# A change to a kernel

A Trainium2 kernel in raw Bass. Each change is traced through the code before it is run; then its result is given, and at the end why.

## The inputs

From the reference program:

~~~python
kernel_name = 'mk_dlrm_tower_d1_rec_r8_dc2d2c'
~~~

The reference program's inputs, by name, type and shape:

~~~text
r_dense: float32 [512, 128]
ids: int32 [512, 26]
tbl_0: float32 [1250, 128]
tbl_1: float32 [125000, 128]
tbl_2: float32 [1250, 128]
tbl_3: float32 [1250, 128]
tbl_4: float32 [1000, 128]
tbl_5: float32 [1250, 128]
tbl_6: float32 [1250, 128]
tbl_7: float32 [1000, 128]
tbl_8: float32 [1000, 128]
tbl_9: float32 [1250, 128]
tbl_10: float32 [1250, 128]
tbl_11: float32 [1000, 128]
tbl_12: float32 [1000, 128]
tbl_13: float32 [12500, 128]
tbl_14: float32 [1250, 128]
tbl_15: float32 [1000, 128]
tbl_16: float32 [1250, 128]
tbl_17: float32 [1250, 128]
tbl_18: float32 [1250, 128]
tbl_19: float32 [12500, 128]
tbl_20: float32 [1000, 128]
tbl_21: float32 [1000, 128]
tbl_22: float32 [1000, 128]
tbl_23: float32 [12500, 128]
tbl_24: float32 [1250, 128]
tbl_25: float32 [1000, 128]
W_top1: float32 [479, 512]
b_top1: float32 [512]
W_top2: float32 [512, 256]
b_top2: float32 [256]
W_top3: float32 [256, 1]
~~~

## The kernel

This version passes the check below.

~~~python
from contextlib import ExitStack
import concourse.bass as bass
from concourse import mybir
VOCABS = [1250, 125000, 1250, 1250, 1000, 1250, 1250, 1000, 1000, 1250, 1250, 1000, 1000, 12500, 1250, 1000,
          1250, 1250, 1250, 12500, 1000, 1000, 1000, 12500, 1250, 1000]
P = 128
B = 512
F = len(VOCABS)
HOT = [4, 7, 8, 11, 12, 15, 20, 21, 22, 25]
GATHERED = [f for f in range(F) if f not in HOT]
NH, NG = len(HOT), len(GATHERED)
V = F + 1
KH = 8
HP = P
KD = 6
RAW = 4
HALF = 64
TILE = 2 * HALF
TILES = B // TILE
LAST = TILES - 1
HALVES = B // HALF
CHUNKS = B * NG // P
GROUP = 4
GROUPS = CHUNKS // GROUP
QUAD = 32
PER = HALF // 4
RUN = 4
TWICE = range(10, 16)
EXTRA = len(TWICE)
SIZE = V + EXTRA
SLOTS = 5
EARLY = 3
QUAD_FIRST = (0, 5, 17, 22)
SMALL = ((2, 11), (3, 14))
MIDDLE = range(10, 18)
LATE = [first + slot for first in QUAD_FIRST for slot in range(EARLY, SLOTS)]
DENSE = 24
HOT_AT = [v for v in range(V) if v not in MIDDLE and v not in LATE and v != DENSE]
H1, H2 = 512, 256
N1, N2 = H1 // P, H2 // P
BANK = 512
SCALAR_GROUPS = (0, 1, 3, 4, 6, 8, 10, 12, 14)
def emptied_by_scalar(groups):
    return sum(g in SCALAR_GROUPS for g in range(groups))
def program(nc, table, ids_and_base, dense_t, hot_table, hot_ids, w1_pairs, w1_dense, b1, w2, b2, w3, y):
    f32, f32r, i32, u32 = mybir.dt.float32, mybir.dt.float32r, mybir.dt.int32, mybir.dt.uint32
    ALU = mybir.AluOpType
    ACT = mybir.ActivationFunctionType
    with ExitStack() as ctx:
        def sb(name, shape, dt=f32):
            return ctx.enter_context(nc.sbuf_tensor(name, shape, dt))
        def ps(name, shape):
            return ctx.enter_context(nc.psum_tensor(name, shape, f32))
        def sem(name):
            return ctx.enter_context(nc.semaphore(name))
        ids_sb = sb("ids_sb", [P, 2, CHUNKS], i32)
        rows = sb("rows", [P, CHUNKS], i32)
        gathered = sb("gathered", [P, CHUNKS, P])
        ident = sb("ident", [P, P])
        pick = sb("pick", [P, NH], f32r)
        hot_sb = sb("hot_sb", [HP, RAW, KH, P])
        hot_high = sb("hot_high", [HP, 2, KH, P], f32r)
        hot_low = sb("hot_low", [HP, 2, KH, P], f32r)
        hot_ids_sb = sb("hot_ids_sb", [NH, B], i32)
        hot_ids_r = sb("hot_ids_r", [P, B], f32r)
        hot_rows = sb("hot_rows", [HP, KH])
        onehot = sb("onehot", [HP, 2, KH, B], f32r)
        distance = sb("distance", [HP, KH - KD, B])
        dense_sb = sb("dense_sb", [P, B])
        vecs = sb("vecs", [P, B // RUN, SIZE, RUN])
        pairs = sb("pairs", [P, TILES, SLOTS, TILE])
        w1p_sb = sb("w1p_sb", [P, SLOTS, H1])
        w1d_sb = sb("w1d_sb", [P, H1])
        b1_sb = sb("b1_sb", [P, N1])
        w2_sb = sb("w2_sb", [P, N1, H2])
        b2_sb = sb("b2_sb", [P, N2])
        w3_sb = sb("w3_sb", [P, N2])
        h1_sb = sb("h1_sb", [P, N1, TILE])
        h2_sb = sb("h2_sb", [P, N2, TILE])
        y_sb = sb("y_sb", [1, B])
        found = ps("found", [P, 2, BANK])
        turned = ps("turned", [P, 2, BANK])
        early = ps("early", [P, 2, BANK])
        layers = ps("layers", [P, 2, BANK])
        def dots(half):
            bank = (early, found)[half % 4 // 2][:, half % 2, :]
            return bank.rearrange("p (g c) -> p g c", c=QUAD)
        late_dots = early[:, 0, 0:len(LATE) * PER].rearrange("p (q c g) -> p q c g", q=4, g=PER)
        h1_ps = [[layers[:, i // 2, i % 2 * TILE:(i % 2 + 1) * TILE] for i in range(N1)] for t in range(LAST)]
        h1_ps.append([early[:, 1, 0:TILE], layers[:, 0, 0:TILE], layers[:, 1, 0:TILE], layers[:, 0, TILE:2 * TILE]])
        h2_ps = [[layers[:, 1, (2 + o) * TILE:(3 + o) * TILE] for o in range(N2)] for t in range(LAST)]
        h2_ps.append([found[:, o, 0:TILE] for o in range(N2)])
        y_ps = [layers[0:1, 0, 2 * TILE:3 * TILE] for t in range(LAST)] + [turned[0:1, 1, 0:TILE]]
        whole = vecs[:, :, :, :]
        def vec_ap(sample, position, dims):
            start = whole.offset + (sample // RUN * SIZE + EXTRA + position) * RUN + sample % RUN
            return bass.AP(whole.tensor, start, [whole.ap[0]] + dims)
        def rows_of(sample):
            return vec_ap(sample, -EXTRA, [[RUN, QUAD]])
        def all_of(sample):
            return vec_ap(sample, 0, [[RUN, V]])
        def late_of(sample):
            return vec_ap(sample, LATE[0], [[17 * RUN, 2], [5 * RUN, 2], [RUN, 2]])
        def one_vector(position, first, n):
            return vecs[:, first // RUN:(first + n) // RUN, EXTRA + position, :]
        def middle_part(half, position, n):
            return vec_ap(half * HALF, position, [[SIZE * RUN, HALF // RUN], [RUN, n], [1, RUN]])
        def late_part(half, a):
            return vec_ap(half * HALF, LATE[4 * a], [[SIZE * RUN, HALF // RUN], [5 * RUN, 2], [RUN, 2], [1, RUN]])
        def turned_part(group, first, dims, bank=None):
            bank = turned[:, group % 2 if bank is None else bank, first * HALF:BANK]
            return bass.AP(bank.tensor, bank.offset, [bank.ap[0], [RUN, HALF // RUN]] + dims + [[1, RUN]])
        ids_in = sem("ids_in")
        dense_in = sem("dense_in")
        dense_out = sem("dense_out")
        hot_in = [sem(f"hot_in{f}") for f in range(NH)]
        hot_ids_in = sem("hot_ids_in")
        w1d_in = sem("w1d_in")
        w1_in = sem("w1_in")
        w2_in = sem("w2_in")
        small_in = sem("small_in")
        ident_zero = sem("ident_zero")
        ident_ready = sem("ident_ready")
        hot_rows_ready = sem("hot_rows_ready")
        hot_ids_zero = sem("hot_ids_zero")
        late_zero = sem("late_zero")
        rows_ready = sem("rows_ready")
        landed = [sem(f"landed{c}") for c in range(CHUNKS)]
        pick_ready = sem("pick_ready")
        ids_spread = sem("ids_spread")
        high_ready = sem("high_ready")
        low_ready = sem("low_ready")
        onehot_dve = sem("onehot_dve")
        distance_ready = sem("distance_ready")
        onehot_act = sem("onehot_act")
        found_ready = sem("found_ready")
        found_out = sem("found_out")
        rest_ready = sem("rest_ready")
        rest_out = sem("rest_out")
        turned_ready = sem("turned_ready")
        vecs_dve = sem("vecs_dve")
        vecs_act = sem("vecs_act")
        dots_ready = sem("dots_ready")
        late_ready = sem("late_ready")
        base_dve = sem("base_dve")
        base_act = sem("base_act")
        pairs_dve = sem("pairs_dve")
        pairs_act = sem("pairs_act")
        late_dve = sem("late_dve")
        late_act = sem("late_act")
        h1_first = sem("h1_first")
        h1_second = sem("h1_second")
        h1_last = sem("h1_last")
        h1_act = sem("h1_act")
        h1_dve = sem("h1_dve")
        h2_ready = sem("h2_ready")
        h2_act = sem("h2_act")
        h2_dve = sem("h2_dve")
        y_sum = sem("y_sum")
        y_out = sem("y_out")
        stored = sem("stored")
        def empty_turned(copy, group):
            half = group // 2
            if group % 2 == 0:
                copy(middle_part(half, -EXTRA, EXTRA), turned_part(group, 0, [[HALF, EXTRA]]))
                return copy(middle_part(half, MIDDLE[0], len(MIDDLE)), turned_part(group, 0, [[HALF, len(MIDDLE)]]))
            copy(late_part(half, 0), turned_part(group, 0, [[2 * HALF, 2], [HALF, 2]]))
            return copy(late_part(half, 1), turned_part(group, 4, [[2 * HALF, 2], [HALF, 2]]))
        def lift(engine, copy, half, quads, base_done, done):
            tile = half // 2
            src = dots(half)
            n = SLOTS if half < HALVES - 1 else EARLY
            def samples(j):
                at = half % 2 * HALF + j * PER
                return slice(at, at + PER)
            for q in (2, 3, 0, 1):
                for j in quads:
                    cols = src[QUAD * j:QUAD * (j + 1), :, QUAD_FIRST[q]:QUAD_FIRST[q] + n]
                    last = copy(pairs[QUAD * q:QUAD * (q + 1), tile, 0:n, samples(j)], cols.rearrange("p g t -> p t g"))
                if q == 3:
                    last.then_inc(base_done, 1)
            engine.wait_ge(base_done, half + 1)
            for q, first in SMALL:
                for j in quads:
                    cols = src[QUAD * j:QUAD * j + EXTRA, :, first:first + EARLY]
                    last = copy(pairs[QUAD * q:QUAD * q + EXTRA, tile, 0:EARLY, samples(j)],
                                cols.rearrange("p g t -> p t g"))
            last.then_inc(done, 1)
        def lift_late(copy, quads):
            for q in range(4):
                for j in quads:
                    dst = pairs[QUAD * q:QUAD * (q + 1), LAST, EARLY:SLOTS, HALF + j * PER:HALF + (j + 1) * PER]
                    last = copy(dst, late_dots[QUAD * j:QUAD * (j + 1), q, :, :])
            return last
        block = ctx.enter_context(nc.Block())
        @block.sync
        def _(sp):
            sp.dma_start(ids_sb[:, :, :], ids_and_base).then_inc(ids_in, 16)
            for f in range(NH):
                if f >= RAW:
                    sp.wait_ge(low_ready, f - RAW + 1)
                sp.dma_start(hot_sb[:, f % RAW, :, :], hot_table[:, f, :, :]).then_inc(hot_in[f], 16)
                if f == 0:
                    sp.dma_start(dense_sb[:, :], dense_t).then_inc(dense_in, 16)
                    sp.dma_start(w1d_sb[:, :], w1_dense).then_inc(w1d_in, 16)
            sp.dma_start(w1p_sb[:, :, :], w1_pairs).then_inc(w1_in, 16)
            sp.dma_start(b1_sb[:, :], b1).then_inc(small_in, 16)
            sp.dma_start(w2_sb[:, :, :], w2).then_inc(w2_in, 16)
            sp.dma_start(b2_sb[:, :], b2).then_inc(small_in, 16)
            sp.dma_start(w3_sb[:, :], w3).then_inc(small_in, 16)
            sp.wait_ge(y_out, TILES)
            sp.dma_start(y, y_sb[:, :]).then_inc(stored, 16)
            sp.wait_ge(stored, 16)
        @block.gpsimd
        def _(pool):
            nc.gpsimd.memset(ident[:, :], 0.0).then_inc(ident_zero, 1)
            pool.wait_ge(ident_zero, 1)
            nc.gpsimd.affine_select(out=ident[:, :], in_=ident[:, :], compare_op=ALU.not_equal, fill=1.0,
                                    base=0, pattern=[[-1, P]], channel_multiplier=1).then_inc(ident_ready, 1)
            nc.gpsimd.iota(hot_rows[:, :], [[1, KH]], base=0, channel_multiplier=KH,
                           allow_small_or_imprecise_dtypes=True).then_inc(hot_rows_ready, 1)
            pool.wait_ge(rows_ready, 1)
            for c in range(CHUNKS):
                nc.gpsimd.indirect_dma_start(
                    gathered[:, c, :], None, table,
                    bass.IndirectOffsetOnAxis(rows[:, c:c + 1].bitcast(u32), 0),
                ).then_inc(landed[c], 16)
        @block.tensor
        def _(pe):
            def spread_ids(f, bank):
                chosen = pick[:, f:f + 1].to_broadcast([P, HP])
                nc.tensor.matmul(bank, chosen, hot_ids_r[:, :], start=True, stop=True).then_inc(ids_spread, 1)
            def high_part(f, first, n):
                for k in range(KH):
                    if first == 0 and k in (0, KD // 2):
                        pe.wait_ge(onehot_dve, 2 * f + (1 if k == 0 else 2))
                    if first == 0 and k == KD:
                        pe.wait_ge(onehot_act, f + 1)
                    nc.tensor.matmul(found[:, f % 2, first:first + n], hot_high[:, f % 2, k, :],
                                     onehot[:, f % 2, k, first:first + n], start=k == 0, stop=False)
            def low_part(f, first, n):
                for k in range(KH):
                    last = nc.tensor.matmul(found[:, f % 2, first:first + n], hot_low[:, f % 2, k, :],
                                            onehot[:, f % 2, k, first:first + n], start=False, stop=k == KH - 1)
                return last
            def look_up(f, n):
                if f >= 2:
                    pe.wait_ge(found_out, f - 1)
                pe.wait_ge(high_ready, f + 1)
                high_part(f, 0, n)
                if f + 2 < NH:
                    spread_ids(f + 2, early[:, f % 2, :])
                pe.wait_ge(low_ready, f + 1)
                low_part(f, 0, n).then_inc(found_ready, 1)
            def emptied(groups):
                pe.wait_ge(vecs_act, emptied_by_scalar(groups))
                if groups > emptied_by_scalar(groups):
                    pe.wait_ge(vecs_dve, groups - emptied_by_scalar(groups))
            def turn(group):
                if group >= 2:
                    emptied(group - 1)
                for c in range(group * GROUP, (group + 1) * GROUP):
                    pe.wait_ge(landed[c], 16)
                    at = c % GROUP * P
                    last = nc.tensor.transpose(turned[:, group % 2, at:at + P], gathered[:, c, :], ident[:, :])
                last.then_inc(turned_ready, 1)
            def turn_last():
                emptied(GROUPS - 1)
                for c in range(CHUNKS - GROUP, CHUNKS):
                    pe.wait_ge(landed[c], 16)
                    at = c % 2 * P
                    bank = 1 if c < CHUNKS - 2 else 0
                    last = nc.tensor.transpose(turned[:, bank, at:at + P], gathered[:, c, :], ident[:, :])
                    if c == CHUNKS - 3:
                        last.then_inc(turned_ready, 1)
                last.then_inc(turned_ready, 1)
            def dot_products(half, first=0, n=PER):
                if first == 0:
                    emptied(2 * half + 2 if half < HALVES - 1 else 2 * half + 1)
                    if half >= 4:
                        pe.wait_ge(pairs_dve, half - 3)
                        pe.wait_ge(pairs_act, half - 3)
                bank = dots(half)
                for g in range(first, first + n):
                    for j in range(4):
                        s = half * HALF + j * PER + g
                        last = nc.tensor.matmul(bank[QUAD * j:QUAD * (j + 1), g, 0:V], rows_of(s), all_of(s),
                                                start=True, stop=True)
                if first + n == PER:
                    last.then_inc(dots_ready, 1)
            def late_dot_products():
                pe.wait_ge(vecs_act, emptied_by_scalar(GROUPS) + 1)
                pe.wait_ge(vecs_dve, GROUPS - emptied_by_scalar(GROUPS))
                for g in range(PER):
                    for j in range(4):
                        s = (HALVES - 1) * HALF + j * PER + g
                        out = late_dots[QUAD * j:QUAD * (j + 1), :, :, g].rearrange("p q c -> p (q c)")
                        last = nc.tensor.matmul(out, rows_of(s), late_of(s), start=True, stop=True)
                last.then_inc(late_ready, 1)
            def dense_part(t, i, start=True):
                nc.tensor.matmul(h1_ps[t][i], w1d_sb[:, i * P:(i + 1) * P], dense_sb[:, t * TILE:(t + 1) * TILE],
                                 start=start, stop=False, skip_group_check=True)
            def pairs_part(t, i, slots):
                for s in slots:
                    last = nc.tensor.matmul(h1_ps[t][i], w1p_sb[:, s, i * P:(i + 1) * P], pairs[:, t, s, :],
                                            start=False, stop=s == SLOTS - 1, skip_group_check=True)
                return last
            def lifted(halves):
                pe.wait_ge(pairs_dve, halves)
                pe.wait_ge(pairs_act, halves)
            def first_layer(t, i):
                if i == 0:
                    if t:
                        pe.wait_ge(h1_act, t)
                    if t >= 2:
                        pe.wait_ge(y_out, t - 1)
                if i == 2 and t:
                    pe.wait_ge(h2_dve, t)
                if t:
                    dense_part(t, i)
                if i == 0:
                    lifted(2 * t + 2)
                last = pairs_part(t, i, range(SLOTS))
                if i == 1:
                    last.then_inc(h1_first, 1)
                if i == 3:
                    last.then_inc(h1_second, 1)
            def second_part(t, o, i):
                return nc.tensor.matmul(h2_ps[t][o], w2_sb[:, i, o * P:(o + 1) * P], h1_sb[:, i, :],
                                        start=i == 0, stop=i == N1 - 1)
            def second_layer(t):
                pe.wait_ge(h1_act, t + 1)
                pe.wait_ge(h1_dve, t + 1)
                for o in range(N2):
                    for i in range(N1):
                        last = second_part(t, o, i)
                last.then_inc(h2_ready, 1)
            def third_layer(t):
                if t < LAST:
                    pe.wait_ge(h1_act, min(t + 2, LAST))
                else:
                    pe.wait_ge(h2_act, 1)
                if t < LAST:
                    pe.wait_ge(h2_dve, t + 1)
                nc.tensor.matmul(y_ps[t], w3_sb[:, 0:1], h2_sb[:, 0, :], start=True, stop=False)
                if t == LAST:
                    pe.wait_ge(h2_dve, t + 1)
                nc.tensor.matmul(y_ps[t], w3_sb[:, 1:2], h2_sb[:, 1, :], start=False, stop=True).then_inc(y_sum, 1)
            pe.wait_ge(pick_ready, 1)
            spread_ids(0, early[:, 0, :])
            spread_ids(0, found[:, 1, :])
            spread_ids(1, early[:, 1, :])
            pe.wait_ge(dense_in, 16)
            pe.wait_ge(w1d_in, 16)
            dense_part(0, 0)
            dense_part(0, 1, start=False)
            dense_part(0, 2)
            dense_part(0, 3, start=False)
            for f in range(NH - 1):
                look_up(f, B)
                if f >= 2:
                    turn(f - 2)
            look_up(NH - 1, B // 2)
            turn(7)
            pe.wait_ge(dense_out, 1)
            pe.wait_ge(found_out, NH)
            dot_products(0)
            high_part(NH - 1, B // 2, B // 2)
            dot_products(1)
            low_part(NH - 1, B // 2, B // 2).then_inc(rest_ready, 1)
            dot_products(2)
            turn(8)
            pe.wait_ge(w1_in, 16)
            first_layer(0, 0)
            pe.wait_ge(rest_out, 1)
            dot_products(3, 0, PER // 2)
            first_layer(0, 1)
            dot_products(3, PER // 2, PER // 2)
            first_layer(0, 2)
            turn(9)
            first_layer(0, 3)
            dot_products(4)
            pe.wait_ge(w2_in, 16)
            second_layer(0)
            first_layer(1, 0)
            turn(10)
            first_layer(1, 1)
            first_layer(1, 2)
            turn(11)
            first_layer(1, 3)
            pe.wait_ge(small_in, 48)
            third_layer(0)
            dot_products(5)
            second_layer(1)
            turn(12)
            first_layer(2, 0)
            first_layer(2, 1)
            turn(13)
            first_layer(2, 2)
            first_layer(2, 3)
            third_layer(1)
            dot_products(6)
            second_layer(2)
            turn(14)
            dense_part(LAST, 0)
            dot_products(7)
            third_layer(2)
            dense_part(LAST, 2)
            turn_last()
            lifted(2 * TILES)
            pairs_part(LAST, 0, range(EARLY))
            pairs_part(LAST, 2, range(EARLY))
            late_dot_products()
            pe.wait_ge(y_out, LAST)
            dense_part(LAST, 1)
            dense_part(LAST, 3, start=False)
            pairs_part(LAST, 1, range(EARLY))
            pairs_part(LAST, 3, range(EARLY))
            pe.wait_ge(late_dve, 1)
            pe.wait_ge(late_act, 1)
            for i in (1, 3, 0, 2):
                pairs_part(LAST, i, range(EARLY, SLOTS)).then_inc(h1_last, 1)
            for i in (1, 0, 3, 2):
                if i % 2 == 0:
                    pe.wait_ge(h1_act, LAST + 1 + i // 2)
                else:
                    pe.wait_ge(h1_dve, LAST + 1 + i // 2)
                for o in range(N2):
                    second = nc.tensor.matmul(h2_ps[LAST][o], w2_sb[:, i, o * P:(o + 1) * P], h1_sb[:, i, :],
                                              start=i == 1, stop=i == 2)
            second.then_inc(h2_ready, 1)
            third_layer(LAST)
        @block.vector
        def _(dve):
            copy = nc.vector.tensor_copy
            def one_hot(f):
                if f:
                    dve.wait_ge(distance_ready, f + 1)
                else:
                    dve.wait_ge(ids_spread, 1)
                if f >= 2:
                    dve.wait_ge(found_ready, f - 1)
                n = KD // 2
                for k in (0, n):
                    nc.vector.tensor_tensor(
                        onehot[:, f % 2, k:k + n, :],
                        early[:, f % 2, :].unsqueeze(1).to_broadcast([HP, n, B]),
                        hot_rows[:, k:k + n].unsqueeze(2).to_broadcast([HP, n, B]), ALU.is_equal,
                    ).then_inc(onehot_dve, 1)
                dve.wait_ge(high_ready, f + 1)
                nc.vector.tensor_tensor(hot_low[:, f % 2, :, :], hot_sb[:, f % RAW, :, :],
                                        hot_high[:, f % 2, :, :].bitcast(f32), ALU.subtract).then_inc(low_ready, 1)
            def vectors(group):
                dve.wait_ge(turned_ready, group + 1)
                empty_turned(copy, group).then_inc(vecs_dve, 1)
            def products(half):
                dve.wait_ge(dots_ready, half + 1)
                lift(dve, copy, half, (0, 1), base_dve, pairs_dve)
            def rectify(t, i):
                return nc.vector.tensor_scalar(h1_sb[:, i, :], h1_ps[t][i], b1_sb[:, i:i + 1], 0.0, ALU.add, ALU.max)
            def hidden(t):
                dve.wait_ge(h1_second, t + 1)
                rectify(t, 2)
                rectify(t, 3).then_inc(h1_dve, 1)
            def second_hidden(t, outputs):
                dve.wait_ge(h2_ready, t + 1)
                for o in outputs:
                    last = nc.vector.tensor_scalar(h2_sb[:, o, :], h2_ps[t][o], b2_sb[:, o:o + 1], 0.0,
                                                   ALU.add, ALU.max)
                last.then_inc(h2_dve, 1)
            nc.vector.memset(hot_ids_r[:, :].bitcast(f32), 0.0).then_inc(hot_ids_zero, 1)
            for a in range(2):
                nc.vector.memset(late_part(HALVES - 1, a), 0.0).then_inc(late_zero, 1)
            dve.wait_ge(ids_in, 16)
            nc.vector.tensor_tensor(rows[:, :], ids_sb[:, 0, :], ids_sb[:, 1, :], ALU.add).then_inc(rows_ready, 1)
            dve.wait_ge(hot_rows_ready, 1)
            for f in range(NH):
                one_hot(f)
                if f in (6, 9):
                    vectors(f - 4)
            dve.wait_ge(dense_in, 16)
            copy(one_vector(DENSE, 0, B), dense_sb[:, :].rearrange("p (n r) -> p n r", r=RUN)).then_inc(dense_out, 1)
            vectors(7)
            products(0)
            products(1)
            dve.wait_ge(rest_ready, 1)
            copy(one_vector(HOT_AT[NH - 1], B // 2, B // 2),
                 found[:, (NH - 1) % 2, B // 2:B].rearrange("p (n r) -> p n r", r=RUN)).then_inc(rest_out, 1)
            products(2)
            products(3)
            vectors(9)
            dve.wait_ge(small_in, 48)
            hidden(0)
            products(4)
            second_hidden(0, range(N2))
            vectors(11)
            hidden(1)
            products(5)
            second_hidden(1, range(N2))
            vectors(13)
            hidden(2)
            products(6)
            second_hidden(2, range(N2))
            products(7)
            dve.wait_ge(turned_ready, GROUPS + 1)
            dve.wait_ge(dots_ready, HALVES)
            copy(late_part(HALVES - 1, 1), turned_part(GROUPS - 1, 0, [[2 * HALF, 2], [HALF, 2]], 0)).then_inc(vecs_dve, 1)
            dve.wait_ge(late_ready, 1)
            lift_late(copy, (0, 1)).then_inc(late_dve, 1)
            for i in (1, 3):
                dve.wait_ge(h1_last, 2)
                rectify(LAST, i).then_inc(h1_dve, 1)
            second_hidden(LAST, (1,))
        @block.scalar
        def _(act):
            def copy(dst, src):
                return nc.scalar.activation(dst, src, ACT.Copy)
            def distances(f, bank):
                act.wait_ge(ids_spread, f + 2)
                if f:
                    act.wait_ge(onehot_act, f)
                for k in range(KD, KH):
                    last = nc.scalar.activation(distance[:, k - KD, :], bank, ACT.Abs,
                                                bias=hot_rows[:, k:k + 1], scale=-1.0)
                last.then_inc(distance_ready, 1)
            def one_hot(f):
                if f >= 2:
                    act.wait_ge(found_ready, f - 1)
                act.wait_ge(distance_ready, f + 1)
                nc.scalar.activation(onehot[:, f % 2, KD:KH, :], distance[:, :, :], ACT.Relu,
                                     bias=1.0, scale=-1.0).then_inc(onehot_act, 1)
            def high(f):
                act.wait_ge(hot_in[f], 16)
                if f >= 2:
                    act.wait_ge(found_ready, f - 1)
                copy(hot_high[:, f % 2, :, :], hot_sb[:, f % RAW, :, :]).then_inc(high_ready, 1)
            def keep_found(f, n):
                act.wait_ge(found_ready, f + 1)
                copy(one_vector(HOT_AT[f], 0, n),
                     found[:, f % 2, 0:n].rearrange("p (n r) -> p n r", r=RUN)).then_inc(found_out, 1)
            def vectors(group):
                act.wait_ge(turned_ready, group + 1)
                empty_turned(copy, group).then_inc(vecs_act, 1)
            def products(half):
                act.wait_ge(dots_ready, half + 1)
                lift(act, copy, half, (2, 3), base_act, pairs_act)
            def rectify(t, i):
                return nc.scalar.activation(h1_sb[:, i, :], h1_ps[t][i], ACT.Relu, bias=b1_sb[:, i:i + 1])
            def hidden(t):
                act.wait_ge(h1_first, t + 1)
                rectify(t, 0)
                rectify(t, 1).then_inc(h1_act, 1)
            def result(t):
                act.wait_ge(y_sum, t + 1)
                copy(y_sb[0:1, t * TILE:(t + 1) * TILE], y_ps[t]).then_inc(y_out, 1)
            act.dma_start(hot_ids_sb[:, :], hot_ids).then_inc(hot_ids_in, 16)
            act.wait_ge(ident_ready, 1)
            copy(pick[:, :], ident[:, 0:NH])
            act.wait_ge(hot_ids_in, 16)
            act.wait_ge(hot_ids_zero, 1)
            copy(hot_ids_r[0:NH, :], hot_ids_sb[:, :]).then_inc(pick_ready, 1)
            act.wait_ge(hot_rows_ready, 1)
            distances(0, found[:, 1, :])
            high(0)
            one_hot(0)
            distances(1, early[:, 1, :])
            for f in range(NH):
                if f + 1 < NH:
                    high(f + 1)
                    one_hot(f + 1)
                if f >= 1:
                    keep_found(f - 1, B)
                if f >= 3 and f - 3 in SCALAR_GROUPS:
                    vectors(f - 3)
                if f + 2 < NH:
                    distances(f + 2, early[:, f % 2, :])
            keep_found(NH - 1, B // 2)
            products(0)
            products(1)
            vectors(8)
            products(2)
            products(3)
            act.wait_ge(small_in, 48)
            hidden(0)
            products(4)
            vectors(10)
            hidden(1)
            result(0)
            products(5)
            vectors(12)
            hidden(2)
            result(1)
            products(6)
            vectors(14)
            products(7)
            act.wait_ge(turned_ready, GROUPS)
            act.wait_ge(dots_ready, HALVES)
            copy(late_part(HALVES - 1, 0), turned_part(GROUPS - 1, 0, [[2 * HALF, 2], [HALF, 2]])).then_inc(vecs_act, 1)
            result(2)
            act.wait_ge(late_ready, 1)
            lift_late(copy, (2, 3)).then_inc(late_act, 1)
            for i in (0, 2):
                act.wait_ge(h1_last, 3 + i // 2)
                rectify(LAST, i).then_inc(h1_act, 1)
            act.wait_ge(h2_ready, LAST + 1)
            nc.scalar.activation(h2_sb[:, 0, :], h2_ps[LAST][0], ACT.Relu, bias=b2_sb[:, 0:1]).then_inc(h2_act, 1)
            result(LAST)
def kernel(**inputs):
    import numpy as np
    import concourse.bacc as bacc
    from concourse.bass_utils import run_bass_kernel_spmd
    x = {name: np.asarray(a) for name, a in inputs.items()}
    def chunked(a):
        by_half = a.reshape(HALVES, HALF, NG).transpose(0, 2, 1)
        return by_half.reshape(CHUNKS, P).T
    first = np.cumsum([0] + [VOCABS[f] for f in GATHERED[:-1]]).astype(np.int32)
    w1 = x["W_top1"]
    ref_number = [0] * V
    for fields, positions in ((HOT, HOT_AT), (GATHERED, list(MIDDLE) + LATE)):
        for f, v in zip(fields, positions):
            ref_number[v] = f + 1
    pair_row = {pair: r for r, pair in enumerate(zip(*np.triu_indices(V, k=1)))}
    row_vector = list(TWICE) + list(range(QUAD - EXTRA))
    w1_pairs = np.zeros((P, SLOTS, H1), w1.dtype)
    placed = set()
    for slot in reversed(range(SLOTS)):
        for quad, first_column in enumerate(QUAD_FIRST):
            small = dict(SMALL).get(quad) if slot < EARLY else None
            for row, n in enumerate(row_vector):
                m = first_column + slot if small is None or row >= EXTRA else small + slot
                pair = tuple(sorted((ref_number[n], ref_number[m])))
                if n != m and pair not in placed:
                    placed.add(pair)
                    w1_pairs[QUAD * quad + row, slot] = w1[pair_row[pair]]
    assert len(placed) == V * F // 2
    n_pairs = V * F // 2
    hot_table = np.zeros((HP * KH, NH, P), w1.dtype)
    for i, f in enumerate(HOT):
        hot_table[:VOCABS[f], i] = x[f"tbl_{f}"]
    arrays = {
        "table": np.concatenate([x[f"tbl_{f}"] for f in GATHERED]),
        "ids_and_base": np.ascontiguousarray(
            np.stack([chunked(x["ids"][:, GATHERED]), chunked(np.tile(first, (B, 1)))], axis=1)),
        "dense_t": np.ascontiguousarray(x["r_dense"].T),
        "hot_table": np.ascontiguousarray(hot_table.reshape(HP, KH, NH, P).transpose(0, 2, 1, 3)),
        "hot_ids": np.ascontiguousarray(x["ids"][:, HOT].T),
        "w1_pairs": w1_pairs,
        "w1_dense": np.ascontiguousarray(w1[n_pairs:]),
        "b1": np.ascontiguousarray(x["b_top1"].reshape(N1, P).T),
        "w2": np.ascontiguousarray(x["W_top2"].reshape(N1, P, H2).transpose(1, 0, 2)),
        "b2": np.ascontiguousarray(x["b_top2"].reshape(N2, P).T),
        "w3": np.ascontiguousarray(x["W_top3"].reshape(N2, P).T),
    }
    nc = bacc.Bacc("TRN2", target_bir_lowering=False, num_devices=1)
    aps = [nc.dram_tensor(name, a.shape, mybir.dt.from_np(a.dtype), kind="ExternalInput").ap()
           for name, a in arrays.items()]
    y = nc.dram_tensor("y", (1, B), mybir.dt.float32, kind="ExternalOutput").ap()
    program(nc, *aps, y)
    r = run_bass_kernel_spmd(nc, [arrays], core_ids=[0])
    return r.results[0]["y"].reshape(B, 1)
~~~

## The check

Each version is built for the chip and then run in the instruction-level simulator with its race detector on. The run must end, and the outputs must be finite and agree with the reference within bounds. A version can fail by a data race, a semaphore race, a deadlock, NaN or inf, wrong values, a read of memory that it has not written, or a refusal by the build. The simulator fills memory that was never written with NaN and refuses most reads of bytes that still belong to an earlier tile. The race detector takes semaphore waits and drains, with what follows from them, as order. Queue order serves between TensorE's matmuls and transposes, except in the row-tile case below; on another engine it does not order a compute instruction's write after an earlier compute instruction's read, whatever the distance. It also counts as data races, when nothing orders them, two engines on one PSUM bank and 32-partition quadrant, reads included; two matmuls from different row tiles of one tiling mode into one bank and quadrant; and two Pool instructions in which different Q7 cores both read or both write the same 16 partitions, the cores being counted from each operand's start partition. A wait on an engine's compute instruction covers its earlier compute instructions. Most reads of SBUF or PSUM bytes last written under another tensor's name are refused, padding included.

## Change 1, to the kernel above

~~~diff
--- before.py
+++ after.py
@@ -24,7 +24,7 @@
 GROUPS = CHUNKS // GROUP
 QUAD = 32
 PER = HALF // 4
-RUN = 4
+RUN = 2
 TWICE = range(10, 16)
 EXTRA = len(TWICE)
 SIZE = V + EXTRA
@@ -39,7 +39,8 @@
 H1, H2 = 512, 256
 N1, N2 = H1 // P, H2 // P
 BANK = 512
-SCALAR_GROUPS = (0, 1, 3, 4, 6, 8, 10, 12, 14)
+SCALAR_GROUPS = (0, 1, 2, 3, 4, 6, 8, 13, 14)
+WARM = (8, 10)
 def emptied_by_scalar(groups):
     return sum(g in SCALAR_GROUPS for g in range(groups))
 def program(nc, table, ids_and_base, dense_t, hot_table, hot_ids, w1_pairs, w1_dense, b1, w2, b2, w3, y):
@@ -76,7 +77,7 @@
         b2_sb = sb("b2_sb", [P, N2])
         w3_sb = sb("w3_sb", [P, N2])
         h1_sb = sb("h1_sb", [P, N1, TILE])
-        h2_sb = sb("h2_sb", [P, N2, TILE])
+        h2_sb = sb("h2_sb", [P, 2, N2, TILE])
         y_sb = sb("y_sb", [1, B])
         found = ps("found", [P, 2, BANK])
         turned = ps("turned", [P, 2, BANK])
@@ -232,10 +233,11 @@
                 nc.tensor.matmul(bank, chosen, hot_ids_r[:, :], start=True, stop=True).then_inc(ids_spread, 1)
             def high_part(f, first, n):
                 for k in range(KH):
-                    if first == 0 and k in (0, KD // 2):
-                        pe.wait_ge(onehot_dve, 2 * f + (1 if k == 0 else 2))
-                    if first == 0 and k == KD:
-                        pe.wait_ge(onehot_act, f + 1)
+                    parts = f + (1 if f == NH - 1 and first else 0)
+                    if k in (0, KD // 2):
+                        pe.wait_ge(onehot_dve, 2 * parts + (1 if k == 0 else 2))
+                    if k == KD:
+                        pe.wait_ge(onehot_act, parts + 1)
                     nc.tensor.matmul(found[:, f % 2, first:first + n], hot_high[:, f % 2, k, :],
                                      onehot[:, f % 2, k, first:first + n], start=k == 0, stop=False)
             def low_part(f, first, n):
@@ -252,6 +254,9 @@
                     spread_ids(f + 2, early[:, f % 2, :])
                 pe.wait_ge(low_ready, f + 1)
                 low_part(f, 0, n).then_inc(found_ready, 1)
+            def rest(f):
+                high_part(f, B // 2, B // 2)
+                low_part(f, B // 2, B // 2).then_inc(rest_ready, 1)
             def emptied(groups):
                 pe.wait_ge(vecs_act, emptied_by_scalar(groups))
                 if groups > emptied_by_scalar(groups):
@@ -288,15 +293,17 @@
                                                 start=True, stop=True)
                 if first + n == PER:
                     last.then_inc(dots_ready, 1)
-            def late_dot_products():
-                pe.wait_ge(vecs_act, emptied_by_scalar(GROUPS) + 1)
-                pe.wait_ge(vecs_dve, GROUPS - emptied_by_scalar(GROUPS))
-                for g in range(PER):
+            def late_dot_products(first, n):
+                if first == 0:
+                    pe.wait_ge(vecs_act, emptied_by_scalar(GROUPS) + 1)
+                    pe.wait_ge(vecs_dve, GROUPS - emptied_by_scalar(GROUPS))
+                for g in range(first, first + n):
                     for j in range(4):
                         s = (HALVES - 1) * HALF + j * PER + g
                         out = late_dots[QUAD * j:QUAD * (j + 1), :, :, g].rearrange("p q c -> p (q c)")
                         last = nc.tensor.matmul(out, rows_of(s), late_of(s), start=True, stop=True)
-                last.then_inc(late_ready, 1)
+                if first + n == PER:
+                    last.then_inc(late_ready, 1)
             def dense_part(t, i, start=True):
                 nc.tensor.matmul(h1_ps[t][i], w1d_sb[:, i * P:(i + 1) * P], dense_sb[:, t * TILE:(t + 1) * TILE],
                                  start=start, stop=False, skip_group_check=True)
@@ -309,17 +316,16 @@
                 pe.wait_ge(pairs_dve, halves)
                 pe.wait_ge(pairs_act, halves)
             def first_layer(t, i):
-                if i == 0:
-                    if t:
+                if t:
+                    if i < 2:
                         pe.wait_ge(h1_act, t)
-                    if t >= 2:
+                    else:
+                        pe.wait_ge(h1_dve, t)
+                        pe.wait_ge(h2_dve, t)
+                    if t >= 2 and i < 2:
                         pe.wait_ge(y_out, t - 1)
-                if i == 2 and t:
-                    pe.wait_ge(h2_dve, t)
-                if t:
                     dense_part(t, i)
-                if i == 0:
-                    lifted(2 * t + 2)
+                lifted(2 * t + 2)
                 last = pairs_part(t, i, range(SLOTS))
                 if i == 1:
                     last.then_inc(h1_first, 1)
@@ -336,85 +342,103 @@
                         last = second_part(t, o, i)
                 last.then_inc(h2_ready, 1)
             def third_layer(t):
+                if 0 < t < LAST:
+                    pe.wait_ge(y_out, t)
                 if t < LAST:
                     pe.wait_ge(h1_act, min(t + 2, LAST))
                 else:
                     pe.wait_ge(h2_act, 1)
                 if t < LAST:
                     pe.wait_ge(h2_dve, t + 1)
-                nc.tensor.matmul(y_ps[t], w3_sb[:, 0:1], h2_sb[:, 0, :], start=True, stop=False)
+                nc.tensor.matmul(y_ps[t], w3_sb[:, 0:1], h2_sb[:, t % 2, 0, :], start=True, stop=False)
                 if t == LAST:
                     pe.wait_ge(h2_dve, t + 1)
-                nc.tensor.matmul(y_ps[t], w3_sb[:, 1:2], h2_sb[:, 1, :], start=False, stop=True).then_inc(y_sum, 1)
+                nc.tensor.matmul(y_ps[t], w3_sb[:, 1:2], h2_sb[:, t % 2, 1, :], start=False, stop=True).then_inc(y_sum, 1)
+            def warm_up(n):
+                for _ in range(n):
+                    nc.tensor.transpose(turned[:, 0, 0:P], ident[:, :], ident[:, :])
+            pe.wait_ge(ident_ready, 1)
+            warm_up(WARM[0])
             pe.wait_ge(pick_ready, 1)
             spread_ids(0, early[:, 0, :])
             spread_ids(0, found[:, 1, :])
             spread_ids(1, early[:, 1, :])
-            pe.wait_ge(dense_in, 16)
-            pe.wait_ge(w1d_in, 16)
-            dense_part(0, 0)
-            dense_part(0, 1, start=False)
-            dense_part(0, 2)
-            dense_part(0, 3, start=False)
-            for f in range(NH - 1):
+            spread_ids(1, turned[:, 1, :])
+            warm_up(WARM[1])
+            for f in range(NH - 2):
                 look_up(f, B)
+                if f == 0:
+                    pe.wait_ge(dense_in, 16)
+                    pe.wait_ge(w1d_in, 16)
+                if f < N1:
+                    dense_part(0, f, start=f % 2 == 0)
                 if f >= 2:
                     turn(f - 2)
+            look_up(NH - 2, B // 2)
+            turn(NH - 4)
             look_up(NH - 1, B // 2)
-            turn(7)
             pe.wait_ge(dense_out, 1)
             pe.wait_ge(found_out, NH)
             dot_products(0)
-            high_part(NH - 1, B // 2, B // 2)
+            rest(NH - 2)
+            pe.wait_ge(onehot_dve, 2 * NH + 2)
             dot_products(1)
-            low_part(NH - 1, B // 2, B // 2).then_inc(rest_ready, 1)
-            dot_products(2)
+            rest(NH - 1)
+            pe.wait_ge(rest_out, 1)
+            dot_products(2, 0, PER // 2)
+            turn(7)
+            pe.wait_ge(w1_in, 16)
+            first_layer(0, 2)
+            dot_products(2, PER // 2, PER // 2)
             turn(8)
-            pe.wait_ge(w1_in, 16)
+            first_layer(0, 3)
+            turn(9)
+            pe.wait_ge(rest_out, 2)
+            dot_products(3, 0, PER // 2)
             first_layer(0, 0)
-            pe.wait_ge(rest_out, 1)
-            dot_products(3, 0, PER // 2)
             first_layer(0, 1)
             dot_products(3, PER // 2, PER // 2)
-            first_layer(0, 2)
-            turn(9)
-            first_layer(0, 3)
-            dot_products(4)
+            turn(10)
             pe.wait_ge(w2_in, 16)
             second_layer(0)
+            dot_products(4, 0, PER // 2)
+            turn(11)
             first_layer(1, 0)
-            turn(10)
+            dot_products(4, PER // 2, PER // 2)
             first_layer(1, 1)
+            turn(12)
+            dot_products(5, 0, PER // 2)
             first_layer(1, 2)
-            turn(11)
             first_layer(1, 3)
+            dot_products(5, PER // 2, PER // 2)
+            turn(13)
+            second_layer(1)
+            dot_products(6, 0, PER // 2)
             pe.wait_ge(small_in, 48)
             third_layer(0)
-            dot_products(5)
-            second_layer(1)
-            turn(12)
+            dot_products(6, PER // 2, PER // 2)
+            first_layer(2, 2)
+            turn(14)
             first_layer(2, 0)
+            dense_part(LAST, 0)
+            dot_products(7, 0, PER // 2)
             first_layer(2, 1)
-            turn(13)
-            first_layer(2, 2)
             first_layer(2, 3)
+            turn_last()
+            dot_products(7, PER // 2, PER // 2)
             third_layer(1)
-            dot_products(6)
             second_layer(2)
-            turn(14)
-            dense_part(LAST, 0)
-            dot_products(7)
+            late_dot_products(0, PER // 2)
+            lifted(2 * TILES)
+            pairs_part(LAST, 0, range(EARLY))
             third_layer(2)
             dense_part(LAST, 2)
-            turn_last()
-            lifted(2 * TILES)
-            pairs_part(LAST, 0, range(EARLY))
-            pairs_part(LAST, 2, range(EARLY))
-            late_dot_products()
+            late_dot_products(PER // 2, PER // 2)
             pe.wait_ge(y_out, LAST)
             dense_part(LAST, 1)
             dense_part(LAST, 3, start=False)
             pairs_part(LAST, 1, range(EARLY))
+            pairs_part(LAST, 2, range(EARLY))
             pairs_part(LAST, 3, range(EARLY))
             pe.wait_ge(late_dve, 1)
             pe.wait_ge(late_act, 1)
@@ -433,26 +457,35 @@
         @block.vector
         def _(dve):
             copy = nc.vector.tensor_copy
-            def one_hot(f):
-                if f:
-                    dve.wait_ge(distance_ready, f + 1)
-                else:
-                    dve.wait_ge(ids_spread, 1)
-                if f >= 2:
-                    dve.wait_ge(found_ready, f - 1)
+            def compare(f, first, n_samples):
                 n = KD // 2
                 for k in (0, n):
                     nc.vector.tensor_tensor(
-                        onehot[:, f % 2, k:k + n, :],
-                        early[:, f % 2, :].unsqueeze(1).to_broadcast([HP, n, B]),
-                        hot_rows[:, k:k + n].unsqueeze(2).to_broadcast([HP, n, B]), ALU.is_equal,
+                        onehot[:, f % 2, k:k + n, first:first + n_samples],
+                        early[:, f % 2, first:first + n_samples].unsqueeze(1).to_broadcast([HP, n, n_samples]),
+                        hot_rows[:, k:k + n].unsqueeze(2).to_broadcast([HP, n, n_samples]), ALU.is_equal,
                     ).then_inc(onehot_dve, 1)
+            def one_hot(f, n_samples):
+                if f >= 2:
+                    dve.wait_ge(distance_ready, f + 1)
+                    dve.wait_ge(found_ready, f - 1)
+                else:
+                    dve.wait_ge(ids_spread, 1 + 2 * f)
+                compare(f, 0, n_samples)
                 dve.wait_ge(high_ready, f + 1)
                 nc.vector.tensor_tensor(hot_low[:, f % 2, :, :], hot_sb[:, f % RAW, :, :],
                                         hot_high[:, f % 2, :, :].bitcast(f32), ALU.subtract).then_inc(low_ready, 1)
+            def keep_rest(f, n):
+                dve.wait_ge(rest_ready, n)
+                copy(one_vector(HOT_AT[f], B // 2, B // 2),
+                     found[:, f % 2, B // 2:B].rearrange("p (n r) -> p n r", r=RUN)).then_inc(rest_out, 1)
             def vectors(group):
                 dve.wait_ge(turned_ready, group + 1)
                 empty_turned(copy, group).then_inc(vecs_dve, 1)
+            def late_vectors():
+                dve.wait_ge(turned_ready, GROUPS + 1)
+                dve.wait_ge(dots_ready, HALVES)
+                copy(late_part(HALVES - 1, 1), turned_part(GROUPS - 1, 0, [[2 * HALF, 2], [HALF, 2]], 0)).then_inc(vecs_dve, 1)
             def products(half):
                 dve.wait_ge(dots_ready, half + 1)
                 lift(dve, copy, half, (0, 1), base_dve, pairs_dve)
@@ -465,7 +498,7 @@
             def second_hidden(t, outputs):
                 dve.wait_ge(h2_ready, t + 1)
                 for o in outputs:
-                    last = nc.vector.tensor_scalar(h2_sb[:, o, :], h2_ps[t][o], b2_sb[:, o:o + 1], 0.0,
+                    last = nc.vector.tensor_scalar(h2_sb[:, t % 2, o, :], h2_ps[t][o], b2_sb[:, o:o + 1], 0.0,
                                                    ALU.add, ALU.max)
                 last.then_inc(h2_dve, 1)
             nc.vector.memset(hot_ids_r[:, :].bitcast(f32), 0.0).then_inc(hot_ids_zero, 1)
@@ -475,36 +508,34 @@
             nc.vector.tensor_tensor(rows[:, :], ids_sb[:, 0, :], ids_sb[:, 1, :], ALU.add).then_inc(rows_ready, 1)
             dve.wait_ge(hot_rows_ready, 1)
             for f in range(NH):
-                one_hot(f)
-                if f in (6, 9):
-                    vectors(f - 4)
+                one_hot(f, B if f < NH - 1 else B // 2)
             dve.wait_ge(dense_in, 16)
             copy(one_vector(DENSE, 0, B), dense_sb[:, :].rearrange("p (n r) -> p n r", r=RUN)).then_inc(dense_out, 1)
+            compare(NH - 1, B // 2, B // 2)
+            vectors(5)
+            products(0)
+            keep_rest(NH - 2, 1)
+            products(1)
             vectors(7)
-            products(0)
-            products(1)
-            dve.wait_ge(rest_ready, 1)
-            copy(one_vector(HOT_AT[NH - 1], B // 2, B // 2),
-                 found[:, (NH - 1) % 2, B // 2:B].rearrange("p (n r) -> p n r", r=RUN)).then_inc(rest_out, 1)
+            keep_rest(NH - 1, 2)
             products(2)
-            products(3)
             vectors(9)
             dve.wait_ge(small_in, 48)
             hidden(0)
+            products(3)
+            vectors(10)
+            vectors(11)
+            second_hidden(0, range(N2))
             products(4)
-            second_hidden(0, range(N2))
-            vectors(11)
+            vectors(12)
             hidden(1)
             products(5)
             second_hidden(1, range(N2))
-            vectors(13)
+            products(6)
             hidden(2)
-            products(6)
+            late_vectors()
+            products(7)
             second_hidden(2, range(N2))
-            products(7)
-            dve.wait_ge(turned_ready, GROUPS + 1)
-            dve.wait_ge(dots_ready, HALVES)
-            copy(late_part(HALVES - 1, 1), turned_part(GROUPS - 1, 0, [[2 * HALF, 2], [HALF, 2]], 0)).then_inc(vecs_dve, 1)
             dve.wait_ge(late_ready, 1)
             lift_late(copy, (0, 1)).then_inc(late_dve, 1)
             for i in (1, 3):
@@ -516,18 +547,18 @@
             def copy(dst, src):
                 return nc.scalar.activation(dst, src, ACT.Copy)
             def distances(f, bank):
-                act.wait_ge(ids_spread, f + 2)
+                act.wait_ge(ids_spread, 2 + 2 * f if f < 2 else f + 3)
                 if f:
                     act.wait_ge(onehot_act, f)
                 for k in range(KD, KH):
                     last = nc.scalar.activation(distance[:, k - KD, :], bank, ACT.Abs,
                                                 bias=hot_rows[:, k:k + 1], scale=-1.0)
                 last.then_inc(distance_ready, 1)
-            def one_hot(f):
+            def one_hot(f, first=0, n=B):
                 if f >= 2:
                     act.wait_ge(found_ready, f - 1)
                 act.wait_ge(distance_ready, f + 1)
-                nc.scalar.activation(onehot[:, f % 2, KD:KH, :], distance[:, :, :], ACT.Relu,
+                nc.scalar.activation(onehot[:, f % 2, KD:KH, first:first + n], distance[:, :, first:first + n], ACT.Relu,
                                      bias=1.0, scale=-1.0).then_inc(onehot_act, 1)
             def high(f):
                 act.wait_ge(hot_in[f], 16)
@@ -541,6 +572,10 @@
             def vectors(group):
                 act.wait_ge(turned_ready, group + 1)
                 empty_turned(copy, group).then_inc(vecs_act, 1)
+            def late_vectors():
+                act.wait_ge(turned_ready, GROUPS)
+                act.wait_ge(dots_ready, HALVES)
+                copy(late_part(HALVES - 1, 0), turned_part(GROUPS - 1, 0, [[2 * HALF, 2], [HALF, 2]])).then_inc(vecs_act, 1)
             def products(half):
                 act.wait_ge(dots_ready, half + 1)
                 lift(act, copy, half, (2, 3), base_act, pairs_act)
@@ -563,39 +598,37 @@
             distances(0, found[:, 1, :])
             high(0)
             one_hot(0)
-            distances(1, early[:, 1, :])
+            distances(1, turned[:, 1, :])
             for f in range(NH):
                 if f + 1 < NH:
                     high(f + 1)
-                    one_hot(f + 1)
+                    one_hot(f + 1, 0, B if f + 1 < NH - 1 else B // 2)
                 if f >= 1:
-                    keep_found(f - 1, B)
+                    keep_found(f - 1, B if f < NH - 1 else B // 2)
                 if f >= 3 and f - 3 in SCALAR_GROUPS:
                     vectors(f - 3)
                 if f + 2 < NH:
                     distances(f + 2, early[:, f % 2, :])
             keep_found(NH - 1, B // 2)
+            one_hot(NH - 1, B // 2, B // 2)
             products(0)
             products(1)
             vectors(8)
             products(2)
-            products(3)
             act.wait_ge(small_in, 48)
             hidden(0)
+            products(3)
             products(4)
-            vectors(10)
             hidden(1)
+            vectors(13)
+            products(5)
             result(0)
-            products(5)
-            vectors(12)
+            vectors(14)
+            products(6)
             hidden(2)
+            late_vectors()
+            products(7)
             result(1)
-            products(6)
-            vectors(14)
-            products(7)
-            act.wait_ge(turned_ready, GROUPS)
-            act.wait_ge(dots_ready, HALVES)
-            copy(late_part(HALVES - 1, 0), turned_part(GROUPS - 1, 0, [[2 * HALF, 2], [HALF, 2]])).then_inc(vecs_act, 1)
             result(2)
             act.wait_ge(late_ready, 1)
             lift_late(copy, (2, 3)).then_inc(late_act, 1)
@@ -603,7 +636,7 @@
                 act.wait_ge(h1_last, 3 + i // 2)
                 rectify(LAST, i).then_inc(h1_act, 1)
             act.wait_ge(h2_ready, LAST + 1)
-            nc.scalar.activation(h2_sb[:, 0, :], h2_ps[LAST][0], ACT.Relu, bias=b2_sb[:, 0:1]).then_inc(h2_act, 1)
+            nc.scalar.activation(h2_sb[:, LAST % 2, 0, :], h2_ps[LAST][0], ACT.Relu, bias=b2_sb[:, 0:1]).then_inc(h2_act, 1)
             result(LAST)
 def kernel(**inputs):
     import numpy as np
~~~

### Trace

**Step 1, the hunks in order.**
- `RUN` 4→2: layout of `vecs` and every AP built on it.
- `SCALAR_GROUPS` becomes (0,1,2,3,4,6,8,13,14); `WARM` is new.
- `h2_sb` gains a parity axis.
- `high_part` always waits; `rest(f)` is new, on `found` columns 256:512.
- `late_dot_products` can be split.
- `first_layer` waits are redistributed; `third_layer` gains a `y_out` wait.
- `warm_up` writes `turned` bank 0; a fourth initial `spread_ids` goes to `turned` bank 1.
- The PE, DVE and ACT schedules are reordered; features 8 and 9 are both halved on PE; the feature 9 one-hot is halved on DVE and ACT.

**Step 2, layout and space.** With RUN=2, `vec_ap` starts at `(sample//2*SIZE+EXTRA+position)*2+sample%2`. Writers (`one_vector`, `middle_part`, `late_part`) and readers (`rows_of`, `all_of`, `late_of`) all use RUN. AP ranks do not change, and 64/2=32 runs per half. `vecs` stays 512·33·4 = 67584 bytes.

The SBUF sum is formed because it is large: 512+256+32768+512+40+16384+8192+8192+2048+2048+32+32768+4096+2048+67584+10240+10240+2048+16+4096+8+8+2048+2048+2048 = 210280 bytes. Rounding the small tensors adds about a hundred. The Trainium skill's SBUF page leaves about 208 KiB = 212992, so it fits.

**Step 3, initial spreads.** `ids_spread` reads 1 for early0, 2 for found1, 3 for early1, 4 for turned1. DVE waits `1 + 2 * f`: 1 and 3. ACT waits 2 for found1 and 4 for turned1. At f=2 ACT waits 5, raised in `look_up(0)`; at f=9 it waits 12, raised in `look_up(7)`.

Can PE overwrite early f%2 under DVE? `high_part(f)` waits `onehot_dve` 2f+2 before the spread. Can `turn(1)` overwrite turned1 under `distances(1)`? It follows `look_up(3)`, whose `onehot_act` wait of 4 lies after `distances(1)`. ACT reads bank 1 while `warm_up` writes bank 0. For f≥2 DVE reads early only after `distance_ready` f+1, so the two readers never share a bank.

**Step 4, features 8 and 9.** `onehot_dve` reaches 18 for f=8, 20 for the first half of 9, and 22 after `compare(NH - 1, B // 2, B // 2)`. `onehot_act` reaches 10, then 11 with the late half. `rest(8)` waits 17, 18 and 9; `rest(9)` has parts=10 and waits 21, 22 and 11.

The late ACT half reads `distance`, which no later `distances` overwrites. Onehot slot 1 was last read in full by `look_up(7)`, and both engines wait `found_ready` 8. No feature 10 replaces `hot_high` or `hot_low`.

Does dot_products(1) overwrite early1 while DVE still compares? `pe.wait_ge(onehot_dve, 2 * NH + 2)` precedes it. `rest` writes found after `found_out` 10. dot_products(2) takes found0 after `rest_out` 1, dot_products(3) takes found1 after 2. Second-half samples (256 up) are first read in half 4, after `rest_out` 2.

**Step 5, turned groups.** ACT empties 0..4 and 6 in its loop (f=3..7 and 9), then 8, 13, 14. DVE empties 5, 7, 9, 10, 11, 12. Both ascend.

Counts: `turn(7)` needs act 5, dve 1. `turn(10)` needs 7 and 2. `turn(12)` needs 7 and 4 (5,7,9,10). `turn(13)` needs 7 and 5. `turn(14)` needs 7 and 6. `turn_last` and dot_products(7) need 9 and 6. Each names exactly the earlier users. Late counts are 10 and 16−9=7, and DVE does six groups plus `late_vectors`.

**Step 6, PE against the other queues, for cycles.** PE: dot0, rest8, dot1, rest9, then `rest_out` 1. DVE: vectors(5), products(0), keep_rest(8), all feedable. dot3 needs group 7 and `rest_out` 2; DVE reaches both after products(1).

`second_layer(0)` needs DVE hidden(0), which follows vectors(9); `turn(9)` is already issued. `turn(12)` needs vectors(10), after products(3), after dot3b. `first_layer(1,2)` needs `h2_dve` 1; second_hidden(0) precedes products(4). `second_layer(1)` needs DVE hidden(1) after vectors(12), fed by `turn(12)`.

dot6a needs ACT vectors(13), fed by `turn(13)`. `first_layer(2,0)` needs `y_out` 1; result(0) follows products(5), fed by dot5b. dot7a needs vectors(14), fed by `turn(14)`. `third_layer(1)` needs ACT hidden(2), after products(6); dot6b is done. Both `late_vectors` need `dots_ready` 8 and `turned_ready` 16/17, which PE issues before `third_layer(1)`. `third_layer(2)` needs `y_out` 2 and `h2_dve` 3, both after products(7). No cycle.

**Step 7, the layers banks.** In tile 0 the order is i=2,3,0,1. DVE hidden(0) reads bank 1 while PE fills bank 0; `second_layer(0)` writes bank 1 only after `h1_dve` 1. `first_layer(1,0)` and (1,1) write bank 0 after `h1_act` 1 while DVE reads h2 in bank 1.

`third_layer(0)` writes bank 0 after `h1_act` 2; ACT hidden(1) is done. `first_layer(2,2)` writes bank 1 after `h1_dve` and `h2_dve` 2, without `y_out`; y lies in bank 0, so none is needed. `first_layer(2,0)` and (2,1) wait `y_out` 1. `third_layer(2)` waits `y_out` 2, closing the read of the shared y columns.

**Step 8, has_written bits.** The Trainium skill's PSUM page says a start clears the whole bank's bits in its quadrants. Is a group open when another starts? The dense seeds of tile 0 use start on 0 and 2 only. Later `first_layer` calls each finish within one call. `dense_part(LAST, 0)` opens early1 after `lifted(6)`, so products(5) has finished with that bank; dots 7 use found1 and late dots early0. `dense_part(LAST, 2)` opens layers bank 1 after `h2_dve` 3, with no later start there. `dense_part(LAST, 1)` starts bank 0 after `y_out` 3, and part 3 follows without start.

**Step 9, SBUF reuse.** h1_sb for tile 1 is rewritten after `h1_first`/`h1_second` 2, issued behind `second_layer(0)`; tile 2's follow `second_layer(1)`. h2_sb parity 0 is rewritten after `h2_ready` 3, behind `third_layer(0)`; parity 1 after `h2_ready` 4, behind `third_layer(1)`. Matmuls complete in order by the TensorE page. `late_vectors` rewrites half 7's zeros only after `dots_ready` 8. late_dots write early0 after products(4), covered by `lifted(6)`. The warm-up reads `ident` after `ident_ready`. w3 is first used after `small_in` 48, w2 after `w2_in`.

**Step 10, weighing.** No hunk leaves an unordered access, unmatched count or cycle. The riskiest new access is the late compare of feature 9 on early1 against dot_products(1), closed by `pe.wait_ge(onehot_dve, 2 * NH + 2)`. Next is turned1 as a spread target, closed by the `onehot_act` wait in `look_up(3)`. The forecast is a pass; the residual doubt is a missed ordering in a long reschedule.

Verdict before the run: it passes the check (chance of passing: 86 in 100).

### Result

The version passed the check. It also gave the right result on a Trainium2 chip.

## Why change 1 passed

A near version failed with a data race:

~~~text
RaceCondition: Single-core race (core 0)
READ(h2_sb) without proper synchronization with prior op WRITE(h2_sb) which is DVE instruction #130, but this READ is only synchronized with DVE instructions through #117.
Prior Instruction I-1717 : DVE TensorScalarPtr wait:S[h2_ready]>=2 out=[dt.float32@h2_sb_set:[[256, 128], [1, 128]]] in=[dt.float32@layers_set+768:[[1024, 128], [1, 128]], dt.float32@b2_sb_set:[[2, 128], [1, 1]], 0] op0=AluOpType.add reverse0=False op1=AluOpType.max reverse1=False apply_transpose=False is_tensor_scalar_addr=False is_scalar_tensor_tensor=False is_tensor_tensor_scan=False negate_second_output=False 
[cut]
~~~

From that version to this one:

~~~diff
--- before.py
+++ after.py
@@ -78,5 +78,5 @@
         w3_sb = sb("w3_sb", [P, N2])
         h1_sb = sb("h1_sb", [P, N1, TILE])
-        h2_sb = sb("h2_sb", [P, N2, TILE])
+        h2_sb = sb("h2_sb", [P, 2, N2, TILE])
         y_sb = sb("y_sb", [1, B])
         found = ps("found", [P, 2, BANK])
@@ -351,8 +351,8 @@
                 if t < LAST:
                     pe.wait_ge(h2_dve, t + 1)
-                nc.tensor.matmul(y_ps[t], w3_sb[:, 0:1], h2_sb[:, 0, :], start=True, stop=False)
+                nc.tensor.matmul(y_ps[t], w3_sb[:, 0:1], h2_sb[:, t % 2, 0, :], start=True, stop=False)
                 if t == LAST:
                     pe.wait_ge(h2_dve, t + 1)
-                nc.tensor.matmul(y_ps[t], w3_sb[:, 1:2], h2_sb[:, 1, :], start=False, stop=True).then_inc(y_sum, 1)
+                nc.tensor.matmul(y_ps[t], w3_sb[:, 1:2], h2_sb[:, t % 2, 1, :], start=False, stop=True).then_inc(y_sum, 1)
             def warm_up(n):
                 for _ in range(n):
@@ -499,5 +499,5 @@
                 dve.wait_ge(h2_ready, t + 1)
                 for o in outputs:
-                    last = nc.vector.tensor_scalar(h2_sb[:, o, :], h2_ps[t][o], b2_sb[:, o:o + 1], 0.0,
+                    last = nc.vector.tensor_scalar(h2_sb[:, t % 2, o, :], h2_ps[t][o], b2_sb[:, o:o + 1], 0.0,
                                                    ALU.add, ALU.max)
                 last.then_inc(h2_dve, 1)
@@ -637,5 +637,5 @@
                 rectify(LAST, i).then_inc(h1_act, 1)
             act.wait_ge(h2_ready, LAST + 1)
-            nc.scalar.activation(h2_sb[:, 0, :], h2_ps[LAST][0], ACT.Relu, bias=b2_sb[:, 0:1]).then_inc(h2_act, 1)
+            nc.scalar.activation(h2_sb[:, LAST % 2, 0, :], h2_ps[LAST][0], ACT.Relu, bias=b2_sb[:, 0:1]).then_inc(h2_act, 1)
             result(LAST)
 def kernel(**inputs):
~~~

The change places `second_layer(1)` ahead of `third_layer(0)` on PE. `second_layer(1)` raises `h2_ready` to 2, and that lets DVE `second_hidden(1)` run while tile 0's hidden values still wait for `third_layer(0)`.

With `h2_sb` as `[P, N2, TILE]`, both tiles use the same bytes. The near version's message shows this. The prior write waits for `h2_ready` 2 and goes to the start of `h2_sb`, so it is tile 1, output 0 (DVE #130). The unsynchronised read is likely `third_layer(0)`, whose `pe.wait_ge(h2_dve, t + 1)` asks only for 1. The message does not print the reader; its coverage ends at DVE #117.

`h2_sb[:, t % 2, o, :]` and the matching reads put tile 1 in slot 1. Slot 0 is rewritten for tile 2 only after `h2_ready` 3, raised by `second_layer(2)` behind `third_layer(1)` and `third_layer(0)`. Slot 1 is rewritten for tile 3 after `h2_ready` 4, also behind `third_layer(1)`. The Trainium skill's TensorE page has matmuls complete in program order, so those waits cover the reads.

The deciding rule comes from the message and the check: a read needs a wait or an explicit drain, or what follows from them, that orders it with a write to the same bytes. In the kernel before the change, `third_layer(0)` preceded `second_layer(1)`, which protected the single slot.

The trace in hindsight. The forecast was right. Step 9 decided the near version's point: slot 0 is rewritten after `h2_ready` 3 and slot 1 after 4, each behind the third layer that reads it. It did not say that moving `second_layer(1)` ahead of `third_layer(0)` made the second slot necessary, and step 10 ranked other accesses as riskier.

The recount agrees: 210280 bytes against about 208 KiB, `ids_spread` 5 and 12, `onehot_dve` 21 and 22 with `onehot_act` 11 for `rest(9)`, nine scalar groups and late counts 10 and 7.

The pass settles the doubt about a missed ordering for the simulator's race detector. The correct chip result shows no harm in that run. No step rested on left-out lines.

To carry over. When a reschedule issues a later tile's producing matmuls before an earlier tile's consumer, check whether the buffer between them has a slot per tile in flight, and whether each slot's rewrite waits for a matmul issued behind its last reader.
